# A change to a kernel

A Trainium2 kernel in raw Bass. Each change is traced through the code before it is run; then its result is given, and at the end why.

## The inputs

From the reference program:

~~~python
kernel_name = 'mk_gnn_ffn_d1_gnn_r8_dd4e93'
~~~

The reference program's inputs, by name, type and shape:

~~~text
x: float32 [6250, 256]
src: int32 [100000]
dst: int32 [100000]
edge_weight: float32 [100000]
L0_gnn_W1: float32 [256, 256]
L0_gnn_b1: float32 [256]
L0_gnn_W2: float32 [256, 256]
L0_gnn_b2: float32 [256]
L0_gnn_gamma: float32 [256]
L0_gnn_beta: float32 [256]
L0_ffn_gate_w: float32 [256, 8]
L0_ffn_gate_b: float32 [8]
L0_ffn_W1: float32 [8, 256, 512]
L0_ffn_b1: float32 [8, 512]
L0_ffn_W2: float32 [8, 512, 256]
L0_ffn_b2: float32 [8, 256]
~~~

## The kernel

This version passes the check below. Parts that the changes do not touch are left out, as marked.

~~~python
from contextlib import ExitStack, contextmanager
import concourse.bass as bass
from concourse import mybir
F32 = mybir.dt.float32
I32 = mybir.dt.int32
BF16 = mybir.dt.bfloat16
ALU = mybir.AluOpType
ACT = mybir.ActivationFunctionType
AX_X = mybir.AxisListType.X
P = 128
CH = 7
GT = 14
OH = 8
WIN = 448
DG = 18
NB = 5
STEP = 50
BW = 448
RW = 256
HALO = 48
MAXIN = 40
DQ = 7
KEY = 8192
ASLOTS = 7
XSLOTS = 8
XLEAD = 6
SLACK = 80
SCALED = 3
HOTS = 3
LN_EPS = 1e-05
BN_EPS = 1e-05
class Chain:
    def __init__(self, eng, sem):
        self.eng, self.sem, self.n, self.steps = eng, sem, 0, 0
    def __call__(self, ins):
        ins.then_inc(self.sem, 1)
        self.n, self.steps = self.n + 1, self.steps + 1
        self.eng.wait_ge(self.sem, self.n)
    @contextmanager
    def loop(self, count, steps):
        base, before = self.n, self.steps
        with self.eng.Fori(0, count) as i:
            self.n = i * steps + base
            yield i
            assert self.steps - before == steps, (self.steps - before, steps)
        self.n = base + steps * count
def gnn_ffn(nc, x, src, dst, edge_weight, g_W1, g_b1, g_W2, g_b2, g_gamma, g_beta,
            gate_w, gate_b, e_W1, e_b1, e_W2, e_b2, out):
    N, D = x.shape
    E = src.shape[0]
    NX, _, H = e_W1.shape
    KC = D // P
    HC = H // P
    NT = -(-N // P)
    TAIL = N - (NT - 1) * P
    NP = NT * P
    NCH = NT // CH
    ET = -(-E // (P * 2 * GT)) * 2 * GT
    NG = ET // GT
    RB = -(-(ET + 2 * GT) // P)
    EC = RB * P
    EFULL = E // P // P
    EROWS = E // P - EFULL * P
    EREST = E - (EFULL * P + EROWS) * P
    NW = NP // WIN
    FT = (2 * N + NX * (P - 1)) // P
    assert NT == NCH * CH and NP == NW * WIN and EFULL == RB - 1 and ET % (2 * OH) == 0 and KC == 2
    DT = DG * GT
    DR = DT * P // RW
    CELLS = NB * NP * BW
    UNITS = NB * NT
    PACE = GT * P * N // E
    GG = NG - DG
    assert NG % (2 * DQ) == 0 and DQ * GT * P <= 2 * GT * D + 2 * GT * P + ASLOTS * BW
    RH = HALO + RW + HALO
    HW = RW // 2
    assert HW == P
    BLOCKS = [(b * STEP, (b + 1) * STEP if b < NB - 1 else DT) for b in range(NB)]
# ... lines 79 to 81 left out
    pairs = nc.dram_tensor("pair_weights", (CELLS + DT * P, 1), F32, kind="Internal").ap()
    y_tab = [nc.dram_tensor(f"conv{n}_rows", (NP, D), F32, kind="Internal").ap() for n in range(2)]
    rows_x = nc.dram_tensor("rows_for_experts", (NP + P, D + 4), F32, kind="Internal").ap()
    with ExitStack() as ctx:
        def sb(name, cols, dt=F32):
            return ctx.enter_context(nc.sbuf_tensor(name, [P, cols], dt))
        def sem(name):
            return ctx.enter_context(nc.semaphore(name))
        X = sb("X", NT * D)
        ACC = sb("ACC", KC * NP)
        arena = sb("arena", NX * (KC * H + HC * D))
        acc = ACC[:, :].rearrange("p (c n) -> p c n", c=KC)
        edge_row = [arena[:, n * EC:(n + 1) * EC] for n in range(8)]
        src_row, dst_row, w_row = edge_row[0].bitcast(I32), edge_row[1].bitcast(I32), edge_row[2]
# ... lines 96 to 98 left out
        G = arena[:, 0:at]
        S = arena[:, at:at + 2 * GT * P]
# ... lines 101 to 116 left out
        LO = arena[:, at:at + 2 * OH * P]
        at += 2 * OH * P
        HI = arena[:, at:at + 2 * OH * NT]
# ... lines 120 to 122 left out
        def early(cols, dt=F32):
            nonlocal at
            n = cols if dt == F32 else cols // 2
            at += n
            return ACC[:, at - n:at].bitcast(dt) if dt != F32 else ACC[:, at - n:at]
# ... lines 128 to 145 left out
        def late(cols, dt=F32):
            nonlocal at
            n = -(-cols // 2) if dt == BF16 else cols
            at += n
            a = ACC[:, at - n:at]
            return a if dt == F32 else a.bitcast(dt)[:, 0:cols]
        DX = D + 4
        T8 = NT * NX
        XN = late(2 * CH * DX)
        PAD = 32 * NX
# ... lines 156 to 198 left out
        gw = sb("gw", KC * NX)
        b1g, b2g, gam, bet = [sb(n, D) for n in ("b1g", "b2g", "gam", "bet")]
        gb = sb("gb", NX)
        b2e = sb("b2e", NX * D)
        b1e = sb("b1e", NX * HC)
        deg, dinv, mask, rstd, nmr, sc, nb = [sb(n, NT) for n in ("deg", "dinv", "mask", "rstd", "nmr", "sc", "nb")]
        ln = sb("ln", 2 * D)
        mean_b, scale_b = sb("mean_b", D), sb("scale_b", D)
        b1rows, sd_b = ln, ln[:, 0:D]
        z_sum, sq_sum = tmp[:, 0:D], tmp[:, D:2 * D]
        shift_b, b2_shifted = scale_b, mean_b
        cell_i, cell_w = mean_b[:, 0:DT].bitcast(I32), scale_b[:, 0:DT]
        red, cw1, cw2 = sb("red", NT), sb("cw1", NT), sb("cw2", NT)
        nmean, ssq = sb("nmean", NT), red
# ... lines 213 to 219 left out
        NC = NX + 1
        gate_mean = sb("gate_mean", KC * NC)
        squares = [G[:, 4 * KC * H + n * D:4 * KC * H + (n + 1) * D] for n in range(12)]
        psum = ctx.enter_context(nc.psum_tensor("psum", [P, 8, 512], F32))
        def bank(b, cols, n=1):
            return psum[:, b:b + n, :].rearrange("p b f -> p (b f)")[:, 0:cols]
# ... lines 226 to 231 left out
        dve_chain, act_chain = sem("dve_chain"), sem("act_chain")
        edge_f, edges_turned = sem("edge_f"), sem("edges_turned")
        dstT_set, base_bc, bad_set, bad_sum, flag_set = [sem(n) for n in ("dstT_set", "base_bc", "bad_set", "bad_sum", "flag_set")]
        b1_turned = sem("b1_turned")
        oh_free, hi_ready, deg_done = sem("oh_free"), sem("hi_ready"), sem("deg_done")
        var_set, sd_set, sc_set = sem("var_set"), sem("sd_set"), sem("sc_set")
        lob_ready, deg_summed, deg_spread, deg_turned = [sem(n) for n in ("lob_ready", "deg_summed", "deg_spread", "deg_turned")]
        moments_set, y_ready, y0_act, y0_dve = [sem(n) for n in ("moments_set", "y_ready", "y0_act", "y0_dve")]
        self_turned, self_added = sem("self_turned"), sem("self_added")
        ld_rows, cells_at = sem("ld_rows"), sem("cells_at")
        pairs_summed, pairs_turned, cells_set = sem("pairs_summed"), sem("pairs_turned"), sem("cells_set")
        filled = [sem(f"filled{n}") for n in range(NB)]
        paired = [sem(f"paired{n}") for n in range(NB)]
        a_in = [sem(f"a_in{n}") for n in range(ASLOTS)]
        early_in = [sem(f"early_in{n}") for n in range(3)]
        dense_used, dense_added = sem("dense_used"), sem("dense_added")
        y_stored = [sem(f"y_stored{n}") for n in range(2)]
        gathered = [sem(f"gathered{n}") for n in range(GT)]
        sum_copied, sum_turned = sem("sum_copied"), sem("sum_turned")
        s_ready, summed, added, agg_done = sem("s_ready"), sem("summed"), sem("added"), sem("agg_done")
        gen_staged, gen_turn, gen_gathered = sem("gen_staged"), sem("gen_turn"), sem("gen_gathered")
        sem_gen_chain, fast_chain = sem("gen_chain"), sem("fast_chain")
        gen_s, gen_summed, gen_added = sem("gen_s"), sem("gen_summed"), sem("gen_added")
        lin_done, lin_used = sem("lin_done"), sem("lin_used")
        src_ready = sem("src_ready")
        z_added = sem("z_added")
        sum_done, sq_ready, sq_used = sem("sum_done"), sem("sq_ready"), sem("sq_used")
        first_mean, shift_set, bn_set = sem("first_mean"), sem("shift_set"), sem("bn_set")
        ln_ready, lb_ready, lb_used = [sem(n) for n in ("ln_ready", "lb_ready", "lb_used")]
        squared = sem("squared")
        n_turned, n_copied, logit_done = [sem(n) for n in ("n_turned", "n_copied", "logit_done")]
        lmax_set, exp_done = sem("lmax_set"), sem("exp_done")
        member_set, rank_done = sem("member_set"), sem("rank_done")
        xn_ready, choice_set, choice_in = sem("xn_ready"), sem("choice_set"), sem("choice_in")
        xn_stored = [sem(f"xn_stored{n}") for n in range(2)]
        total_set, iota7_set = sem("total_set"), sem("iota7_set")
        hot_ready, hot_used, slots_done = sem("hot_ready"), sem("hot_used"), sem("slots_done")
        hot_at, hot_place, hot_tile = sem("hot_at"), sem("hot_place"), sem("hot_tile")
        slots_set, row_weights, yb_ready = [
            sem(n) for n in ("slots_set", "row_weights", "yb_ready")]
        may_add = sem("may_add")
        added_out = [sem(f"added_out{n}") for n in range(4)]
        xs_in = [sem(f"xs_in{n}") for n in range(XSLOTS // 2)]
        w1_in = [sem(f"w1_in{n}") for n in range(4)]
        f_turned, f_copied, h_done, h_act, o_done, ys_ready = [sem(n) for n in ("f_turned", "f_copied", "h_done", "h_act", "o_done", "ys_ready")]
        LOADS = 9
        ROW_LOADS = 8
        BEFORE, EARLY = (49, 8), 21
        assert EARLY <= BEFORE[0] and NT % ASLOTS == 0 and (UNITS - EARLY) % ASLOTS == 0
        SETS = -(-NT // 4)
        PER_GROUP = ((15, 2), (27, 4))
        TURN_LAG = 3
        LINEARS, LINEAR_STEP = (6, 4), (2, 3)
        assert EARLY == len(early_at) * ASLOTS
        def units_of(layer):
            n, plan = BEFORE[layer], []
            for g in range(GG):
                up, per = PER_GROUP[layer]
                m = min(BEFORE[layer] + (g + 1) * up // per, UNITS) - n if g < GG - 1 else UNITS - n
                plan.append((n, m))
                n += m
            return plan
        def finished(g):
            return NT if g == NG else max(0, min(NT, (PACE * g - SLACK) // P))
        def blocks_under(t):
            starts = [lo // GT for lo, _ in BLOCKS]
            under = [b for b, g in enumerate(starts)
                     if PACE * g - SLACK < P * (t + 1) and PACE * (g + 1) + SLACK + BW > P * t]
            return under[-1] + 1 if under else 0
# ... lines 301 to 321 left out
        FINISH = [finish_of(layer) for layer in range(2)]
        SLOT_CH = [(NCH + 1) // 2, NCH // 2]
        LAST_STORES = ((0, 4), (4, 2), (6, 1))
        def stored(n, layer):
            more = len(LAST_STORES) - 1 if layer == 1 and n == (NCH - 1) % 2 else 0
            return 16 * (SLOT_CH[n] * (layer + 1) + more)
        FFN_TURNS = (FT - 2) // XSLOTS
        Y_DVE = 4
        SUM_TURN = 2
        def sliding(row, at, n, step, width):
            a = row[:, at:at + 1]
            return bass.AP(a.tensor, a.offset, [a.ap[0], [step, n], [1, width]])
        def by_eights(eng, step):
            for j in range(XSLOTS):
                step(j, j)
            with eng.Fori(1, FFN_TURNS) as i:
                for u in range(XSLOTS):
                    step(i * XSLOTS + u, u)
            for j in range(XSLOTS * FFN_TURNS, FT):
                step(j, j % XSLOTS)
        def slot(n):
            return ring[:, n * D:(n + 1) * D]
        def turned(j):
            return bank((0, 1, 3, 4, 5, 6, 7)[j], D)
        def hot_parts(c):
            rows = slice(c * CH, (c + 1) * CH)
            at = hot_hi[c % HOTS].rearrange("p (n t) -> p n t", t=CH)
            node = hot_node[c % HOTS].rearrange("p (k n t) -> p k n t", t=CH, k=2)
            return rows, at, node
        def rows_of(table, c, tiles=CH):
            return table[bass.ds(c * (CH * P), tiles * P), :].rearrange("(t p) d -> p t d", p=P)
        def tile3(ap, n=CH):
            return ap.rearrange("p (t d) -> p t d", t=n)
        with nc.Block() as block:
            @block.sync
            def _(sp):
# ... lines 358 to 368 left out
                for a, r in ((src, src_h), (dst, dst_h)):
                    rows = a[0:(DR + 1) * RW].rearrange("(p e) -> p e", e=RW)
                    sp.dma_start(r[0:DR, HALO:HALO + RW], rows[0:DR, :]).then_inc(ld_rows, 16)
                    sp.dma_start(r[0:DR, HALO + RW:RH], rows[1:DR + 1, 0:HALO]).then_inc(ld_rows, 16)
                    sp.dma_start(r[1:DR, 0:HALO], rows[0:DR - 1, RW - HALO:RW]).then_inc(ld_rows, 16)
                rows = edge_weight[0:DR * RW].rearrange("(p e) -> p e", e=RW)
                sp.dma_start(w_h[0:DR, HALO:HALO + RW], rows).then_inc(ld_rows, 16)
                sp.dma_start(w_h[0:DR - 1, HALO + RW:RH], rows[1:DR, 0:HALO]).then_inc(ld_rows, 16)
                def load_x():
                    for c in range(NCH):
                        if c < NCH - 1:
                            sp.dma_start(tile3(X[:, c * CH * D:(c + 1) * CH * D]), rows_of(x, c)).then_inc(ld_x[c], 16)
                        else:
                            t0 = (NT - 1) * D
                            sp.dma_start(tile3(X[:, c * CH * D:t0], CH - 1), rows_of(x, c, CH - 1)).then_inc(ld_x[c], 16)
                            sp.dma_start(X[0:TAIL, t0:t0 + D], x[(NT - 1) * P:N, :]).then_inc(ld_x[c], 16)
                for b in range(NB):
                    if b == 1:
                        load_x()
                    sp.dma_start(pairs[b * NP * BW:(b + 1) * NP * BW, :].rearrange("(p r c) o -> p r (c o)", p=P, c=BW // 2),
                                 zeros[:, 0:BW // 2].unsqueeze(1).broadcast_to([P, NP * 2 // P, BW // 2])).then_inc(filled[b], 16)
                sp.dma_start(rows_x[NP:NP + P, 0:D], zeros[:, :]).then_inc(spare_zeroed, 16)
                sp.dma_start(rows_x[NP:NP + P, D:DX], zeros[:, 0:DX - D]).then_inc(spare_zeroed, 16)
                sp.wait_ge(flag_set, 1)
                general = sp.value_load(flag_i[0:1, 0:1], min_val=0, max_val=1)
                def load_early():
                    for q in range(EARLY // ASLOTS):
                        n = q * ASLOTS
                        if n % NT == 0:
                            sp.wait_ge(paired[n // NT], 16 * (BLOCKS[n // NT][1] - BLOCKS[n // NT][0]))
                        sp.dma_start(early_at[q][:, 0:ASLOTS * BW].rearrange("p (u c) -> p u c", c=BW),
                                     pairs[n * P * BW:(n + ASLOTS) * P * BW, :].rearrange("(u p c) o -> p u (c o)", p=P, c=BW)
                                     ).then_inc(early_in[q], 16)
                def load_pairs(layer):
                    for n in range((EARLY, 0)[layer], UNITS):
                        m = layer * UNITS + n
                        u = m % ASLOTS
                        if layer == 0 and n % NT == 0:
                            sp.wait_ge(paired[n // NT], 16 * (BLOCKS[n // NT][1] - BLOCKS[n // NT][0]))
                        sp.wait_ge(dense_used, m - ASLOTS + 1)
                        sp.dma_start(A_in[:, u * BW:(u + 1) * BW],
                                     pairs[n * P * BW:(n + 1) * P * BW, :].rearrange("(p c) o -> p (c o)", c=BW)
                                     ).then_inc(a_in[u], 16)
# ... lines 412 to 436 left out
                for c in range(NCH):
                    sp.wait_ge(lb_used, c + 1)
                    if c < NCH - 1:
                        sp.dma_start(rows_of(out, c), tile3(X[:, c * CH * D:(c + 1) * CH * D])).then_inc(total_set, 16)
# ... lines 441 to 449 left out
                def first_weights(n):
                    e = sp.value_load(texp_i[0:1, n:n + 1], min_val=0, max_val=NX - 1)
                    if n >= 4:
                        sp.wait_ge(h_done, n - 3)
                    sp.dma_start(w1s[:, n % 4 * KC * H:(n % 4 + 1) * KC * H].rearrange("p (c h) -> p c h", c=KC),
                                 e_W1[bass.ds(e, 1), :, :].rearrange("e (c p) h -> p (e c) h", p=P)).then_inc(w1_in[n % 4], 16)
# ... lines 456 to 463 left out
            def _(pool):
# ... lines 465 to 487 left out
                def take_turn(sem_turn, n, at=0):
                    pool.wait_ge(sem_turn, n)
                    g.tensor_tensor(turns[:, at:at + 1], zeros[:, 0:1], zeros[:, 1:2], ALU.add).then_inc(sem_turn, 1)
# ... lines 491 to 499 left out
                            for r in range(BLOCKS[b][0] // 2, BLOCKS[b][1] // 2):
                                t = h * DR + r
                                pool.indirect_dma_start(pairs, bass.IndirectOffsetOnAxis(cell_i[:, t:t + 1], 0),
                                                        cell_w[:, t:t + 1], None).then_inc(paired[b], 16)
                pool.wait_ge(src_ready, 1)
                pool.wait_ge(sc_set, 1)
                for layer in range(2):
                    for n in range(2):
                        pool.wait_ge(y_stored[n], stored(n, layer))
                    with pool.If(general == 0):
                        for k in range(GG):
                            if k >= 2:
                                pool.wait_ge(summed, GG * layer + k - 1)
                            elif layer == 0 and k == 1:
                                pool.wait_ge(dense_used, ASLOTS)
                            for j in range(GT):
                                n, t = k % 2 * GT + j, (DG + k) * GT + j
                                pool.indirect_dma_start(
                                    G[:, n * D:(n + 1) * D], None, y_tab[layer],
                                    bass.IndirectOffsetOnAxis(srcT[:, t:t + 1], 0)).then_inc(gathered[n // 2], 16)
                    with pool.Else():
                        with pool.Fori(0, ET) as i:
                            pool.wait_ge(gen_staged, i + (ET * layer + 1))
                            take_turn(gen_turn, i + (ET * layer + 1))
                            pool.indirect_dma_start(
                                G[:, 0:D], None, y_tab[layer],
                                bass.IndirectOffsetOnAxis(gstg[:, 0:1], 0)).then_inc(gen_gathered, 16)
                pool.wait_ge(bn_set, 1)
                for c in range(NCH):
                    for t in range(c * CH, c * CH + SCALED if c else 0):
                        rows = acc[:, :, t * P:(t + 1) * P]
                        g.tensor_tensor(rows, rows, scale_b[:, :].rearrange("p (c n) -> p c n", c=KC),
                                        ALU.mult).then_inc(lb_ready, 1)
                    for j in range(CH):
                        pool.wait_ge(ln_ready, c * CH + j + 1)
                        a = slot(c % 2 * CH + j)
                        g.tensor_tensor(a, a, bet[:, :], ALU.add).then_inc(lb_ready, 1)
                pool.wait_ge(logit_done, 1)
                g.iota(iota7.rearrange("p (n t) -> p n t", t=CH), [[1, P], [0, CH]], base=0, channel_multiplier=0,
                       allow_small_or_imprecise_dtypes=True)
                g.iota(tile_b.rearrange("p (k t) -> p k t", k=2), [[0, 2], [1, NT]], base=1, channel_multiplier=0,
                       allow_small_or_imprecise_dtypes=True).then_inc(iota7_set, 1)
                pool.wait_ge(choice_set, 1)
                for c in range(NCH):
                    if c >= 2:
                        pool.wait_ge(xn_stored[c % 2], 16 * (c // 2))
                    g.tensor_copy(tile3(XN[:, (c % 2) * CH * DX:(c % 2 + 1) * CH * DX])[:, :, D:DX],
                                  choice[:, 4 * CH * c:4 * CH * (c + 1)].rearrange("p (t k) -> p t k", k=4)
                                  ).then_inc(choice_in, 1)
                pool.wait_ge(choice_set, 2)
                chain(g.tensor_scalar(texp_f[:, :], tile_at[:, :], endx[:, 0:1], None, ALU.is_ge))
                for e in range(1, NX - 1):
                    chain(g.tensor_scalar(tile_past[:, :], tile_at[:, :], endx[:, e:e + 1], None, ALU.is_ge))
                    chain(g.tensor_tensor(texp_f[:, :], texp_f[:, :], tile_past[:, :], ALU.add))
                g.tensor_copy(texp_i[:, :], texp_f[:, :]).then_inc(b1_turned, 1)
                for n in range(2):
                    pool.wait_ge(xn_stored[n], 16 * SLOT_CH[n])
                pool.wait_ge(spare_zeroed, 32)
                pool.wait_ge(total_set, 16 * (NCH + 1))
                def gather(n):
                    u = n % XSLOTS
                    if n >= XSLOTS:
                        pool.wait_ge(f_turned, n - XSLOTS + 1)
                        pool.wait_ge(row_weights, (n - XSLOTS) * 3 + 2)
                    pool.indirect_dma_start(xs[:, u * DX:(u + 1) * DX], None, rows_x,
                                            bass.IndirectOffsetOnAxis(slot_i[:, n:n + 1], 0)).then_inc(xs_in[u // 2], 16)
                def scatter_add(n):
                    u = n % 4
                    pool.wait_ge(ys_ready, n + 1)
                    if n >= 1:
                        other = pool.value_load(gate_i[0:1, n:n + 1], min_val=0, max_val=16)
                    for earlier in range(max(0, n - 3), n):
                        pool.wait_ge(added_out[earlier % 4], other + 16 * (earlier // 4) + 16)
                    if n >= 1:
                        pool.sem_inc(may_add, 1)
                    pool.indirect_dma_start(out, bass.IndirectOffsetOnAxis(slot_i[:, n:n + 1], 0),
                                            ys[:, u * D:(u + 1) * D], None, bounds_check=N - 1, oob_is_err=False,
                                            compute_op=ALU.add).then_inc(added_out[u], 16)
# ... lines 578 to 591 left out
            def _(act):
# ... lines 593 to 598 left out
                act.dma_start(gw[:, :].rearrange("p (c e) -> p c e", c=KC),
                              gate_w.rearrange("(c p) e -> p c e", p=P)).then_inc(ld_const, 16)
                for to, row in ((b1g, g_b1), (b2g, g_b2), (gam, g_gamma), (bet, g_beta), (gb, gate_b)):
                    act.dma_start(to[:, :], row.partition_broadcast(P)).then_inc(ld_const, 16)
                act.dma_start(b2e[:, :], e_b2.rearrange("e d -> (e d)").partition_broadcast(P)).then_inc(ld_const, 16)
# ... lines 604 to 625 left out
                def relu(i):
                    t = FINISH[0][0][i]
                    act.wait_ge(lin_used, i + 1)
                    a.activation(X[:, t * D:(t + 1) * D], tmp[:, (i % 2) * D:(i % 2 + 1) * D], ACT.Relu,
                                 scale=dinv[:, t:t + 1]).then_inc(y_ready, 1)
                def square(i):
                    t = FINISH[1][0][i]
                    if i == 0:
                        act.wait_ge(shift_set, 1)
                    act.wait_ge(lin_used, NT + i + 1)
                    if i >= 2:
                        act.wait_ge(sq_used, i - 1)
                    a.activation(ln[:, (i % 2) * D:(i % 2 + 1) * D].rearrange("p (c n) -> p c n", c=KC),
                                 acc[:, :, t * P:(t + 1) * P], ACT.Square).then_inc(sq_ready, 1)
                def copy_sum(layer, k):
                    act.wait_ge(summed, GG * layer + k + 1)
                    if GG * layer + k >= 2:
                        act.wait_ge(sum_turned, GG * layer + k - 1)
                    a.activation(sum_rows[:, k % 2 * D:(k % 2 + 1) * D], bank(2 * (k % 2), D),
                                 ACT.Copy).then_inc(sum_copied, 1)
# ... lines 646 to 665 left out
                def norm_x(c):
                    act.wait_ge(ld_x[c], 80 if c == NCH - 1 else 32)
                    if c >= 2:
                        act.wait_ge(lb_used, c - 1)
                    for j in range(CH):
                        q = c * CH + j
                        a.activation(slot(c % 2 * CH + j), X[:, q * D:(q + 1) * D], ACT.Identity,
                                     bias=nmr[:, q:q + 1], scale=rstd[:, q:q + 1]).then_inc(ln_ready, 1)
                def copy_turned(c):
                    for j in range(CH):
                        q = c * CH + j
                        act.wait_ge(n_turned, q + 1)
                        a.activation(acc[:, :, q * P:(q + 1) * P], turned(j).rearrange("p (c n) -> p c n", c=KC),
                                     ACT.Copy).then_inc(n_copied, 1)
                act.wait_ge(agg_done, 2)
                norm_x(0)
                act.wait_ge(var_set, 3)
                a.activation(sd_b, scale_b[:, :], ACT.Sqrt).then_inc(sd_set, 1)
                norm_x(1)
                for c in range(NCH):
                    act.wait_ge(lb_used, c + 1)
                    if c + 2 < NCH:
                        norm_x(c + 2)
# ... lines 689 to 701 left out
                def expert_rows(c):
                    if c >= 2:
                        act.wait_ge(xn_stored[c % 2], 16 * (c // 2))
                    for j in range(CH):
                        n, t = (c % 2) * CH + j, CH * c + j
                        a.activation(XN[:, n * DX:n * DX + D], X[:, t * D:(t + 1) * D], ACT.Identity,
                                     bias=nmr[:, t:t + 1], scale=rstd[:, t:t + 1]).then_inc(xn_ready, 1)
                def places(c):
                    _, at, node = hot_parts(c)
                    act.wait_ge(hot_at, c + 1)
                    a.activation(node[:, 0], at, ACT.Copy,
                                 scale=place[:, 0:1]).then_inc(hot_place, 1)
                for c in range(NCH - 2):
                    expert_rows(c)
                for c in range(2 * NCH):
                    places(c)
                    if c in (2, 5):
                        expert_rows(NCH - 2 + c // 3)
                def gelu(j, slot):
                    e = act.value_load(texp_i[0:1, bass.ds(j, 1)], min_val=0, max_val=NX - 1)
                    act.wait_ge(h_done, j + 1)
                    if not isinstance(j, int) or j >= 1:
                        act.wait_ge(o_done, j)
                    for c in range(HC):
                        ins = a.activation(hT[:, slot * H + c * P:slot * H + (c + 1) * P],
                                           psum[:, 2 + slot, c * P:(c + 1) * P], ACT.Gelu,
                                           bias=b1e[:, bass.ds(e * HC + c, 1)])
                    ins.then_inc(h_act, 1)
                def ffn_step(j, u):
                    if not isinstance(j, int) or j + 1 < FT:
                        gelu(j + 1, (u + 1) % 2)
                    act.wait_ge(yb_ready, j + 1)
                    y = u % 4
                    if not isinstance(j, int):
                        act.wait_ge(added_out[y], (j - y) * 4 + 16)
                    elif j >= 4:
                        act.wait_ge(added_out[y], j // 4 * 16 + 16)
                    a.activation(ys[:, y * D:(y + 1) * D], yb[:, (u % 2) * D:(u % 2 + 1) * D], ACT.Copy,
                                 scale=wcol[:, y:y + 1]).then_inc(ys_ready, 1)
# ... lines 741 to 744 left out
            def _(dve):
# ... lines 746 to 814 left out
                SPAN = HALO + HW
# ... lines 816 to 819 left out
                def by_half(ap, h):
                    return ap.rearrange("p (r h) -> p h r", h=2)[:, h]
# ... lines 822 to 945 left out
                def take_self(layer, n, t, b):
                    dve.wait_ge(self_turned, NT * layer + n + 1)
                    v.tensor_copy(acc[:, :, t * P:(t + 1) * P],
                                  bank(b + n % 2, D).rearrange("p (c n) -> p c n", c=KC)).then_inc(self_added, 1)
                def finish(layer, i):
                    t, n = FINISH[layer][0][i], NT * layer + i
                    out_rows = acc[:, :, t * P:(t + 1) * P]
                    dve.wait_ge(lin_done, n + 1)
                    if layer == 0:
# ... lines 955 to 973 left out
                def add_square(i):
                    dve.wait_ge(sq_ready, i + 1)
                    sq = ln[:, (i % 2) * D:(i % 2 + 1) * D]
                    if i == 0:
                        v.tensor_copy(sq_sum, sq).then_inc(sq_used, 1)
                    else:
                        dve.wait_ge(sq_used, i)
                        v.tensor_tensor(sq_sum, sq_sum, sq, ALU.add).then_inc(sq_used, 1)
                def set_shift(chain):
                    t = FINISH[1][0][0]
                    rows = acc[:, :, t * P:(t + 1) * P]
                    dve.wait_ge(first_mean, 1)
                    chain(v.tensor_scalar(shift_b[:, :], bank(4 + (NT + 1) % 2, D), 1.0 / P, None, ALU.mult))
                    v.tensor_tensor(b2_shifted[:, :], b2g[:, :], shift_b[:, :], ALU.subtract)
                    chain(v.tensor_tensor(rows, rows, shift_b[:, :].rearrange("p (c n) -> p c n", c=KC), ALU.subtract))
                    v.tensor_copy(z_sum.rearrange("p (c n) -> p c n", c=KC), rows).then_inc(z_added, 1)
                    v.tensor_copy(dscr[:, :], zeros[:, 0:1]).then_inc(shift_set, 1)
                def finish_rest(layer, first, chain):
                    for i in range(first, NT):
                        if layer == 1 and i == 1:
                            set_shift(chain)
                        finish(layer, i)
                    if layer == 0:
                        for i in range(NT - TURN_LAG, NT):
                            take_self(1, i, FINISH[0][0][i], 6)
                    else:
                        add_square(NT - 1)
                def aggregate(layer):
                    if layer == 0:
                        for n in range(SETS):
                            dve.wait_ge(self_turned, min(4 * n + 4, NT))
                            for t in range(4 * n, min(4 * n + 4, NT), 2):
                                m = min(2, NT - t)
                                v.tensor_copy(acc[:, :, t * P:(t + m) * P].rearrange("p c (t n) -> p c t n", n=P),
                                              bank(t // 2 % 6, m * D).rearrange("p (t c n) -> p c t n", c=KC, n=P)
                                              ).then_inc(self_added, m)
                    dve.wait_ge(self_added, NT * (layer + 1))
                    with dve.If(general == 0):
                        def build(k):
                            for j in range(GT):
                                n, t = k % 2 * GT + j, (DG + k) * GT + j
                                v.tensor_scalar(S[:, n * P:(n + 1) * P], iota[:, 0:P], dst_rel[:, t:t + 1],
                                                wT[:, t:t + 1], ALU.is_equal, ALU.mult).then_inc(s_ready, 1)
                        def base_of(k):
                            return dve.value_load(base_i[0:1, k:k + 1], min_val=0, max_val=NP - P)
                        def add_block(b):
                            at = dve.value_load(block_i[0:1, b:b + 1], min_val=0, max_val=NP - BW)
                            dve.wait_ge(dense_used, UNITS * layer + (b + 1) * NT)
                            dve.wait_ge(added, GG * layer + so_far[0])
                            dve.wait_ge(dense_added, NB * layer + b)
                            a = acc[:, :, bass.ds(at, BW)]
                            v.tensor_tensor(a, a, psum[:, 6:8, 0:BW], ALU.add).then_inc(dense_added, 1)
                            so_far[1] += 1
                        def add_group(k):
                            at = base_of(DG + k)
                            dve.wait_ge(sum_turned, GG * layer + k + 1)
                            dve.wait_ge(added, GG * layer + k)
                            dve.wait_ge(dense_added, NB * layer + so_far[1])
                            a = acc[:, :, bass.ds(at, P)]
                            v.tensor_tensor(a, a, bank(2 * (k % 2) + 1, D).rearrange("p (c n) -> p c n", c=KC),
                                            ALU.add).then_inc(added, 1)
                            so_far[0] += 1
# ... lines 1036 to 1057 left out
                    with dve.Else():
                        with gen_chain.loop(ET, 1) as i:
                            v.tensor_copy(gstg[:, 0:1], srcT[:, bass.ds(i, 1)]).then_inc(gen_staged, 1)
                            gen_chain(v.tensor_scalar(dcol[:, :], offs[:, :], dstT[:, bass.ds(i, 1)], None, ALU.add))
                            for w in range(NW):
                                v.tensor_scalar(S[:, 0:WIN], iota[:, :], dcol[:, w:w + 1], wT[:, bass.ds(i, 1)],
                                                ALU.is_equal, ALU.mult).then_inc(gen_s, 1)
                                dve.wait_ge(gen_summed, i * NW + (ET * NW * layer + w + 1))
                                dve.wait_ge(gen_added, i * NW + (ET * NW * layer + w + 1))
                                a = acc[:, :, w * WIN:(w + 1) * WIN]
                                v.tensor_tensor(a, a, psum[:, 0:2, 0:WIN], ALU.add).then_inc(gen_added, 1)
                        dve.wait_ge(gen_added, 1 + ET * NW * (layer + 1))
                        v.memset(dscr[:, :], 0.0).then_inc(agg_done, 1)
                        finish_rest(layer, 0, gen_chain)
                aggregate(0)
                aggregate(1)
                dve.wait_ge(sum_done, 2)
                chain(v.tensor_scalar(mean_b[:, :], bank(6, D), 1.0 / N, None, ALU.mult))
                chain(v.tensor_tensor(scale_b[:, :], mean_b[:, :], mean_b[:, :], ALU.mult))
                chain(v.scalar_tensor_tensor(out=scale_b[:, :], in0=bank(7, D), scalar=1.0 / N, in1=scale_b[:, :],
                                             op0=ALU.mult, op1=ALU.subtract))
                chain(v.tensor_scalar(scale_b[:, :], scale_b[:, :], 0.0, BN_EPS, ALU.max, ALU.add))
                v.tensor_copy(dscr[:, :], zeros[:, 0:1]).then_inc(var_set, 1)
                dve.wait_ge(sd_set, 3)
                chain(v.reciprocal(scale_b[:, :], sd_b))
                chain(v.tensor_tensor(scale_b[:, :], scale_b[:, :], gam[:, :], ALU.mult))
                chain(v.tensor_tensor(mean_b[:, :], mean_b[:, :], scale_b[:, :], ALU.mult))
                v.tensor_tensor(bet[:, :], bet[:, :], mean_b[:, :], ALU.subtract).then_inc(bn_set, 1)
                for c in range(NCH):
                    n0 = c % 2 * CH * D
                    l3 = tile3(ring[:, n0:n0 + CH * D])
                    conv = [acc[:, k, c * CH * P:(c + 1) * CH * P].rearrange("p (t n) -> p t n", n=P) for k in range(KC)]
                    own = SCALED if c else 0
                    for k in range(KC):
                        ins = v.tensor_tensor(conv[k][:, own:], conv[k][:, own:], scale_b[:, k * P:(k + 1) * P].unsqueeze(1).broadcast_to(
                            [P, CH - own, P]), ALU.mult)
                    chain(ins)
                    dve.wait_ge(lb_ready, CH * (c + 1) + SCALED * c)
                    for k in range(KC):
                        ins = v.tensor_tensor(l3[:, :, k * P:(k + 1) * P], l3[:, :, k * P:(k + 1) * P], conv[k], ALU.add)
                    chain(ins)
                    xc = X[:, c * CH * D:(c + 1) * CH * D]
                    v.scalar_tensor_tensor(out=xc, in0=ring[:, n0:n0 + CH * D], scalar=0.0, in1=xc,
                                           op0=ALU.max, op1=ALU.add).then_inc(lb_used, 1)
                chain(v.tensor_scalar(keep_row[:, :], not_pad[:, 0:1], 1.0, None, ALU.add))
                def by_tile(ap):
                    return ap[:, :].rearrange("p (t e) -> p t e", e=NX)
                def per_tile(ap):
                    return ap[:, :].unsqueeze(2).broadcast_to([P, NT, NX])
                def per_expert(ap):
                    return ap[:, :].unsqueeze(1).broadcast_to([P, NT, NX])
                def tt(o, i0, i1, op):
                    chain(v.tensor_tensor(o, i0, i1, op))
                for j in range(CH):
                    q = (NCH - 1) * CH + j
                    dve.wait_ge(n_turned, q + 1)
                    v.tensor_copy(acc[:, :, q * P:(q + 1) * P], turned(j).rearrange("p (c n) -> p c n", c=KC)
                                  ).then_inc(n_copied, 1)
                dve.wait_ge(squared, NT)
                dve.wait_ge(logit_done, 1)
                gated = bank(2, NT * NC).rearrange("p (t e) -> p t e", e=NC)
                chain(v.tensor_copy(nmr[:, :], gated[:, :, NX]))
                tt(mask[:, :], nmr[:, :], nmr[:, :], ALU.mult)
                chain(v.scalar_tensor_tensor(out=rstd[:, :], in0=ssq[:, :], scalar=1.0 / D, in1=mask[:, :],
                                             op0=ALU.mult, op1=ALU.subtract))
# ... lines 1123 to 1182 left out
                no_tile = pos.rearrange("p (k t) -> p k t", k=2)[:, :, NT - 1]
                chain(v.scalar_tensor_tensor(out=no_tile, in0=not_pad[:, 0:1].broadcast_to([P, 2]), scalar=float(-2 ** 20),
                                             in1=no_tile, op0=ALU.mult, op1=ALU.add))
                chain(v.tensor_copy(pos_i, pos[:, :]))
# ... lines 1187 to 1192 left out
                for c in range(2 * NCH):
                    if c >= HOTS:
                        dve.wait_ge(hot_used, c - HOTS + 1)
                    rows, at, node = hot_parts(c)
                    by_slot = iota7.rearrange("p (n t) -> p n t", t=CH)
                    v.tensor_tensor(at, by_slot[:, 0:FT], pos_hi[:, rows].unsqueeze(1).broadcast_to([P, FT, CH]),
                                    ALU.is_equal).then_inc(hot_at, 1)
                    v.tensor_tensor(hot_lo[c % HOTS].rearrange("p (n t) -> p n t", t=CH), by_slot,
                                    pos_lo[:, rows].unsqueeze(1).broadcast_to([P, P, CH]), ALU.is_equal).then_inc(hot_ready, 1)
                    dve.wait_ge(hot_at, c + 1)
                    v.tensor_tensor(node[:, 1], at, tile_b[:, rows].unsqueeze(1).broadcast_to([P, FT, CH]),
                                    ALU.mult).then_inc(hot_tile, 1)
                dve.wait_ge(slots_done, 1)
# ... lines 1206 to 1215 left out
                def expert_of(j):
                    return dve.value_load(texp_i[0:1, bass.ds(j, 1)], min_val=0, max_val=NX - 1)
# ... lines 1218 to 1232 left out
                def ffn_step(j, u):
                    static = isinstance(j, int)
                    if not static or j + 2 < FT:
                        take_in(j + 2, (u + 2) % XSLOTS)
                    e = expert_of(j)
                    dve.wait_ge(o_done, j + 2)
                    if not static or j >= 2:
                        dve.wait_ge(ys_ready, j - 1)
                    v.tensor_tensor(yb[:, (u % 2) * D:(u % 2 + 1) * D], bank(4 + u % 2, D),
                                    b2e[:, bass.ds(e * D, D)], ALU.add).then_inc(yb_ready, 1)
# ... lines 1243 to 1246 left out
            def _(pe):
                m = nc.tensor
                pe.sem_inc(o_done, 1)
                pe.wait_ge(consts_set, 1)
                def turn_edges(n, rows):
                    for b in range(RB):
                        ins = m.transpose(bank(2 * n, EC, 2)[:, b * P:(b + 1) * P], rows[:, b * P:(b + 1) * P], ident[:, :])
                    ins.then_inc(edges_turned, 1)
                pe.wait_ge(edge_f, 1)
# ... lines 1256 to 1267 left out
                for h in range(2):
                    pe.wait_ge(pairs_summed, h + 1)
                    for x, rows in enumerate((had_f[0:DR, :], wsum[0:DR, :])):
                        ins = m.transpose(bank(h, 2 * DR)[:, x * DR:(x + 1) * DR], rows[:, h * P:(h + 1) * P],
                                          ident[0:DR, 0:DR])
                    ins.then_inc(pairs_turned, 1)
# ... lines 1274 to 1308 left out
                def turn_self(layer, n, t, b):
                    pe.wait_ge(y_ready, n + 1)
                    if n >= 2:
                        pe.wait_ge(self_added, NT * layer + n - 1)
                    for k in range(KC):
                        ins = m.transpose(bank(b + n % 2, D)[:, k * P:(k + 1) * P],
                                          X[:, t * D + k * P:t * D + (k + 1) * P], ident[:, :])
                    ins.then_inc(self_turned, 1)
                def linear(layer, i):
                    t, n, W = FINISH[layer][0][i], NT * layer + i, (W1g, W2g)[layer]
                    if n >= 2:
                        pe.wait_ge(lin_used, n - 1)
                    if layer == 1 and i == 1:
                        pe.wait_ge(shift_set, 1)
                    for k in range(KC):
                        ins = m.matmul(bank(4 + n % 2, D), acc[:, k, t * P:(t + 1) * P], W[:, k * D:(k + 1) * D],
                                       start=(k == 0), stop=(k == KC - 1))
                    ins.then_inc(lin_done, 1)
                    if layer == 0 and i >= TURN_LAG:
                        turn_self(1, i - TURN_LAG, FINISH[0][0][i - TURN_LAG], 6)
                def mean_of_first():
                    t = FINISH[1][0][0]
                    pe.wait_ge(lin_used, NT + 1)
                    m.matmul(bank(4 + (NT + 1) % 2, D).rearrange("p (c n) -> p c n", c=KC), ones[:, :],
                             acc[:, :, t * P:(t + 1) * P], start=True, stop=True).then_inc(first_mean, 1)
                def linear_rest(layer, first):
                    for i in range(first, NT):
                        if layer == 1 and i == 1:
                            mean_of_first()
                        linear(layer, i)
                    if layer == 0:
                        for i in range(NT - TURN_LAG, NT):
                            turn_self(1, i, FINISH[0][0][i], 6)
                def aggregate(layer):
                    pe.wait_ge(sc_set, 1)
                    def turn_set(n):
                        if n >= 3:
                            pe.wait_ge(self_added, 4 * (n - 2))
                        for t in range(4 * n, min(4 * n + 4, NT)):
                            c, j = divmod(t, CH)
                            pe.wait_ge(y0_dve, Y_DVE * c + min(j + 1, Y_DVE))
                            pe.wait_ge(y0_act, (CH - Y_DVE) * c + max(j + 1 - Y_DVE, 0))
                            for k in range(KC):
                                ins = m.transpose(bank(t // 2 % 6, 2 * D)[:, t % 2 * D + k * P:t % 2 * D + (k + 1) * P],
                                                  X[:, t * D + k * P:t * D + (k + 1) * P], ident[:, :])
                        ins.then_inc(self_turned, min(4, NT - 4 * n))
                    with pe.If(general == 0):
                        def unit(n, table):
                            b, t = divmod(n, NT)
                            if t == 0 and b + NB * layer:
                                pe.wait_ge(dense_added, NB * layer + b)
                            for c in range(KC):
                                ins = m.matmul(bank(6 + c, BW), X[:, t * D + c * P:t * D + (c + 1) * P], table,
                                               start=(t == 0), stop=(t == NT - 1))
                            return ins
                        def dense(n, used):
                            mm = layer * UNITS + n - EARLY
                            u = mm % ASLOTS
                            pe.wait_ge(a_in[u], mm // ASLOTS * 16 + 16)
                            ins = unit(n, A_in[:, u * BW:(u + 1) * BW])
                            if used:
                                ins.then_inc(dense_used, used)
                        def turn_sum(k):
                            pe.wait_ge(sum_copied, GG * layer + k + 1)
                            if GG * layer + k >= 2:
                                pe.wait_ge(added, GG * layer + k - 1)
                            for c in range(KC):
                                at = k % 2 * D + c * P
                                ins = m.transpose(bank(2 * (k % 2) + 1, D)[:, c * P:(c + 1) * P], sum_rows[:, at:at + P],
                                                  ident[:, :])
                            ins.then_inc(sum_turned, 1)
# ... lines 1380 to 1450 left out
                def add_up(total, lhs, rhs, first=False, last=False):
                    return m.matmul(total.rearrange("p (c n) -> p c n", c=KC), lhs[:, :], rhs,
                                    start=first, stop=last, skip_group_check=True)
                def by_half(ap):
                    return ap.rearrange("p (c n) -> p c n", c=KC)
                pe.wait_ge(z_added, NT)
                add_up(acc_sum, ones, by_half(z_sum), first=True)
                add_up(acc_sum, not_pad, acc[:, :, (NT - 1) * P:NT * P], last=True).then_inc(sum_done, 1)
                pe.wait_ge(sq_used, NT)
                add_up(acc_sq, ones, by_half(sq_sum), first=True)
                add_up(acc_sq, not_pad, by_half(ln[:, ((NT - 1) % 2) * D:((NT - 1) % 2 + 1) * D]),
                       last=True).then_inc(sum_done, 1)
                def turn_normed(c, j):
                    q = c * CH + j
                    if j == 0:
                        pe.wait_ge(lb_used, c + 1)
                    if c:
                        pe.wait_ge(n_copied, q - CH + 1)
                    for k in range(KC):
                        ins = m.transpose(turned(j)[:, k * P:(k + 1) * P], X[:, q * D + k * P:q * D + (k + 1) * P], ident[:, :])
                    ins.then_inc(n_turned, 1)
                def gate(q):
                    pe.wait_ge(n_copied, q + 1)
                    for k in range(KC):
                        m.matmul(bank(2, NT * NC)[:, q * NC:(q + 1) * NC], acc[:, k, q * P:(q + 1) * P],
                                 gate_mean[:, k * NC:(k + 1) * NC], start=(k == 0), stop=(k == KC - 1))
# ... lines 1477 to 1500 left out
                def expert_of(j):
                    return pe.value_load(texp_i[0:1, bass.ds(j, 1)], min_val=0, max_val=NX - 1)
                def turn_x(j, u, turn_of_pair):
                    if u % 2 == 0:
                        pe.wait_ge(xs_in[u // 2], turn_of_pair)
                    for k in range(KC):
                        ins = m.transpose(bank(u % 2, D)[:, k * P:(k + 1) * P],
                                          xs[:, u * DX + k * P:u * DX + (k + 1) * P], ident[:, :])
                    ins.then_inc(f_turned, 1)
                def hidden(j, s, s4):
                    pe.wait_ge(w1_in[s4], j // 4 * 16 + 16 if isinstance(j, int) else (j - s4) * 4 + 16)
                    pe.wait_ge(f_copied, j + 1)
                    for c in range(HC):
                        for k in range(KC):
                            ins = m.matmul(psum[:, 2 + s, c * P:(c + 1) * P],
                                           w1s[:, s4 * KC * H + k * H + c * P:s4 * KC * H + k * H + (c + 1) * P],
                                           xsT[:, s * D + k * P:s * D + (k + 1) * P], start=(k == 0), stop=(k == KC - 1))
                    ins.then_inc(h_done, 1)
                def output(j, s, e):
                    pe.wait_ge(h_act, j + 1)
                    for c in range(HC):
                        ins = m.matmul(bank(4 + s, D), hT[:, s * H + c * P:s * H + (c + 1) * P],
                                       w2e[:, bass.ds(e * (HC * D) + c * D, D)], start=(c == 0), stop=(c == HC - 1))
                    ins.then_inc(o_done, 1)
# ... lines 1525 to 1527 left out
                def ffn_step(j, u):
                    static = isinstance(j, int)
                    e = expert_of(j)
                    if not static or j + 2 < FT:
                        into = (u + 2) % XSLOTS
                        turn_x(j + 2, into, (j + 2) // XSLOTS * 32 + 16 * min(2, FT - j - 2) if static else
                               (j - u) * (32 // XSLOTS) + 32 * ((u + 2) // XSLOTS + 1))
                    if not static or j + 1 < FT:
                        hidden(j + 1, (u + 1) % 2, (u + 1) % 4)
                    if not static or j >= 2:
                        pe.wait_ge(yb_ready, j - 1)
                    output(j, u % 2, e)
                by_eights(pe, ffn_step)
_INS = ['x', 'src', 'dst', 'edge_weight', 'L0_gnn_W1', 'L0_gnn_b1', 'L0_gnn_W2', 'L0_gnn_b2', 'L0_gnn_gamma',
        'L0_gnn_beta', 'L0_ffn_gate_w', 'L0_ffn_gate_b', 'L0_ffn_W1', 'L0_ffn_b1', 'L0_ffn_W2', 'L0_ffn_b2']
_OUTS = [((6250, 256), 'float32')]
def kernel(**inputs):
# ... lines 1545 to 1550 left out
    for name in _INS:
        a = _np.ascontiguousarray(inputs[name])
        arrays[f"in_{name}_dram"] = a
        args.append(nc.dram_tensor(f"in_{name}_dram", a.shape, _mybir.dt.from_np(a.dtype), kind="ExternalInput").ap())
    for i, (shape, dtype) in enumerate(_OUTS):
        dt = _mybir.dt.from_np(_np.dtype(dtype))
        args.append(nc.dram_tensor(f"out_{i}_dram", shape, dt, kind="ExternalOutput").ap())
# ... lines 1558 to 1561 left out
~~~

## The check

Each version is built for the chip and then run in the instruction-level simulator with its race detector on. The run must end, and the outputs must be finite and agree with the reference within bounds. A version can fail by a data race, a semaphore race, a deadlock, NaN or inf, wrong values, a read of memory that it has not written, or a refusal by the build. The simulator fills memory that was never written with NaN and refuses most reads of bytes that still belong to an earlier tile. The race detector takes semaphore waits and drains, with what follows from them, as order. Queue order serves between TensorE's matmuls and transposes, except in the row-tile case below; on another engine it does not order a compute instruction's write after an earlier compute instruction's read, whatever the distance. It also counts as data races, when nothing orders them, two engines on one PSUM bank and 32-partition quadrant, reads included; two matmuls from different row tiles of one tiling mode into one bank and quadrant; and two Pool instructions in which different Q7 cores both read or both write the same 16 partitions, the cores being counted from each operand's start partition. A wait on an engine's compute instruction covers its earlier compute instructions. Most reads of SBUF or PSUM bytes last written under another tensor's name are refused, padding included.

## Change 1, to the kernel above

~~~diff
--- before.py
+++ after.py
@@ -25,7 +25,6 @@
 XSLOTS = 8
 XLEAD = 6
 SLACK = 80
-SCALED = 3
 HOTS = 3
 LN_EPS = 1e-05
 BN_EPS = 1e-05
@@ -257,7 +256,7 @@
         z_added = sem("z_added")
         sum_done, sq_ready, sq_used = sem("sum_done"), sem("sq_ready"), sem("sq_used")
         first_mean, shift_set, bn_set = sem("first_mean"), sem("shift_set"), sem("bn_set")
-        ln_ready, lb_ready, lb_used = [sem(n) for n in ("ln_ready", "lb_ready", "lb_used")]
+        ln_ready, lb_used = [sem(n) for n in ("ln_ready", "lb_used")]
         squared = sem("squared")
         n_turned, n_copied, logit_done = [sem(n) for n in ("n_turned", "n_copied", "logit_done")]
         lmax_set, exp_done = sem("lmax_set"), sem("exp_done")
@@ -524,16 +523,6 @@
                             pool.indirect_dma_start(
                                 G[:, 0:D], None, y_tab[layer],
                                 bass.IndirectOffsetOnAxis(gstg[:, 0:1], 0)).then_inc(gen_gathered, 16)
-                pool.wait_ge(bn_set, 1)
-                for c in range(NCH):
-                    for t in range(c * CH, c * CH + SCALED if c else 0):
-                        rows = acc[:, :, t * P:(t + 1) * P]
-                        g.tensor_tensor(rows, rows, scale_b[:, :].rearrange("p (c n) -> p c n", c=KC),
-                                        ALU.mult).then_inc(lb_ready, 1)
-                    for j in range(CH):
-                        pool.wait_ge(ln_ready, c * CH + j + 1)
-                        a = slot(c % 2 * CH + j)
-                        g.tensor_tensor(a, a, bet[:, :], ALU.add).then_inc(lb_ready, 1)
                 pool.wait_ge(logit_done, 1)
                 g.iota(iota7.rearrange("p (n t) -> p n t", t=CH), [[1, P], [0, CH]], base=0, channel_multiplier=0,
                        allow_small_or_imprecise_dtypes=True)
@@ -1087,12 +1076,10 @@
                     n0 = c % 2 * CH * D
                     l3 = tile3(ring[:, n0:n0 + CH * D])
                     conv = [acc[:, k, c * CH * P:(c + 1) * CH * P].rearrange("p (t n) -> p t n", n=P) for k in range(KC)]
-                    own = SCALED if c else 0
                     for k in range(KC):
-                        ins = v.tensor_tensor(conv[k][:, own:], conv[k][:, own:], scale_b[:, k * P:(k + 1) * P].unsqueeze(1).broadcast_to(
-                            [P, CH - own, P]), ALU.mult)
-                    chain(ins)
-                    dve.wait_ge(lb_ready, CH * (c + 1) + SCALED * c)
+                        v.tensor_tensor(conv[k], conv[k], scale_b[:, k * P:(k + 1) * P].unsqueeze(1).broadcast_to([P, CH, P]), ALU.mult)
+                    dve.wait_ge(ln_ready, CH * (c + 1))
+                    chain(v.tensor_tensor(l3, l3, bet[:, :].unsqueeze(1).broadcast_to([P, CH, D]), ALU.add))
                     for k in range(KC):
                         ins = v.tensor_tensor(l3[:, :, k * P:(k + 1) * P], l3[:, :, k * P:(k + 1) * P], conv[k], ALU.add)
                     chain(ins)
~~~

### Trace

1. The diff, hunk by hunk.
- Hunk 1 removes `SCALED = 3`.
- Hunk 2 removes the semaphore `lb_ready`; `ln_ready` and `lb_used` stay.
- Hunk 3 removes a Pool block: `wait_ge(bn_set, 1)`, the scaling of some `acc` tiles by `scale_b`, the waits on `ln_ready`, the adds of `bet` into `slot(...)` of `ring`, and all `lb_ready` increments.
- Hunk 4, on DVE: the multiplies cover all of `conv[k]` and lose their `chain`; the wait becomes `ln_ready >= CH*(c+1)`; a chained add of `bet` into `l3` is new.

2. Constants. N=6250, D=256, KC=2, NT=49, CH=7, NCH=7. `n0 = c % 2 * 7 * 256` is 0 or 1792 elements. `l3` is [128, 7, 256]; `slot(n)` is `ring[:, n*256:(n+1)*256]`, so slots 0..6 and 7..13 match the two values of `n0`. `conv[k]` is [128, 7, 128], columns c*896..(c+1)*896 of half k of `acc`.

3. Are removed names still used? In the printed lines `SCALED` appears in its definition, the Pool block and the two DVE lines, all removed. `lb_ready` is the same. The parts left out (aggregate, finish, finish_of, kernel, take_in and others) cannot be checked. Among printed lines no dangling name remains.

4. Is the arithmetic the same? Before, for c=0 DVE scaled tiles 0..6 (`own=0`, Pool range `range(0, 0)` empty). For c=3 Pool scaled tiles 21..23 and DVE 24..27. Now DVE scales all seven tiles in every chunk: c=0 tiles 0..6, c=3 tiles 21..27, c=6 tiles 42..48, each once. The factor is `scale_b[:, k*P:(k+1)*P]` broadcast over tiles, which equals Pool's `(c n)` view of `scale_b`. `bet` is added once per slot through `broadcast_to([P, CH, D])`, then `conv`. The order of additions, (slot + bet) + conv, is unchanged, so the values agree.

5. Operands. `l3`, `bet`, `conv`, `scale_b` are fp32 SBUF tensors on 128 partitions starting at partition 0. The two SBUF inputs start in the same quadrant, so the quadrant hang described in the Trainium skill, "VectorE: DVE Perf Modes", does not arise. The new pattern has three dims with a zero step in the middle, the form of the `scale_b` broadcast beside it. No new memory is allocated and no PSUM is touched.

6. `ln_ready` counts. ACT's `norm_x(c)` increments once per slot, 7 per chunk, issued as `norm_x(0)`, `norm_x(1)`, then `norm_x(c+2)` in order. One engine increments it. DVE waits for 7 at c=0, 28 at c=3, 49 at c=6, and the total is 49. A value of 7(c+1) means the activations of chunks 0..c are complete, so the `bet` add reads written slots. Deadlock? `norm_x(c)` for c>=2 waits `lb_used >= c-1`, raised by DVE chunk c-2. DVE chunk c needs `norm_x(c)`, which among the DVE chunks needs only chunk c-2. `norm_x(0)` precedes the `var_set` wait and `norm_x(1)` follows the Sqrt, neither needing `lb_used`. No cycle forms.

7. Reuse of a ring half. ACT overwrites half c%2 in `norm_x(c+2)` after `lb_used >= c+1`. That increment sits on the last DVE instruction of chunk c, and a wait on an engine's compute instruction covers its earlier compute instructions, including the new `bet` add. The write after read is ordered by that wait.

8. The unchained multiplies. They write `conv[0]` and `conv[1]`, disjoint regions. The next reader is `tensor_tensor(l3[...], l3[...], conv[k], add)`. Between them stands `chain(v.tensor_tensor(l3, l3, bet...))`, which increments `dve_chain` and waits for it. That wait covers the earlier multiplies too. The read of `l3` by the `conv` adds is ordered by the same wait. The final `scalar_tensor_tensor` follows `chain(ins)`. These accesses are closed.

The reads of `acc` and `scale_b` by the multiplies: `scale_b` was last written in `chain(... scale_b, gam, mult)`, waited on by DVE itself. `acc` tiles were written by DVE in `finish` and read by ACT `square` and PE. `add_square` waits `sq_ready`, and `dve.wait_ge(sum_done, 2)` covers PE's earlier matmuls. Tiles formerly scaled by Pool were ordered through `bn_set`, which came after these same DVE waits, so DVE holds that order directly.

9. The new read of `bet` on DVE. The last writer is
`v.tensor_tensor(bet[:, :], bet[:, :], mean_b[:, :], ALU.subtract).then_inc(bn_set, 1)`,
which is not inside `chain`. Before the change its only reader was Pool, behind `pool.wait_ge(bn_set, 1)`. That wait goes with hunk 3, and no printed line waits on `bn_set` any more.

The DVE stream at c=0 is now: write `bet`; multiply `conv[0]`; multiply `conv[1]`; `wait_ge(ln_ready, 7)`; add reading `bet`. Does any wait cover the write? The two multiplies carry no increment and no wait, since hunk 4 removed `chain(ins)` there. `ln_ready >= 7` comes from `norm_x(0)`, whose waits are `agg_done >= 2` and `ld_x[0]`. `agg_done` is raised inside `aggregate(1)`, long before the `bet` write, so nothing follows from it for that write. The `chain` on the add waits after the add, not before it.

Does queue order serve? The Trainium skill, "VectorE: DVE Perf Modes", states that a same-engine read after write is not made safe by the pipeline drain and that the compiler treats it as needing a semaphore. It also reports that one intervening DVE op removed the stale read in measurements, and two intervene here. On the chip the value would probably be right. The check says that the race detector takes waits and drains as order, and names queue order as serving between TensorE's matmuls and transposes, except in the row-tile case. It spells out the write-after-read case for other engines and does not spell out read after write at a distance of three. No semaphore edge joins the write of `bet` and its first read at c=0. For c>=1 the chain waits of chunk 0 cover it.

10. Other waits lost on Pool. The block held `bn_set` and `ln_ready` waits. Pool's next line is `pool.wait_ge(logit_done, 1)`. PE's `gate` follows `n_copied`, which follows `n_turned` and `lb_used`, so `logit_done` lies after those events; its increment line is left out. The iotas stay behind it. The chain count on DVE stays at two per chunk and is computed by `Chain` itself.

11. Between chunks on DVE. The last instruction of chunk c reads ring half c%2 and writes `X`. Chunk c+1 writes other `acc` columns and the other ring half. Chunk c+2's `bet` add rewrites half c%2 after the chain waits of chunk c+1, which cover that read.

12. Weighing. Counts, values, operands and ring reuse all close. One access stays open: the read of `bet` at c=0 has no wait on the instruction that writes it, on every schedule, because both the `bn_set` waiter and the intermediate `chain` were removed. The open question is whether the detector accepts two intervening instructions as order; if it does, the version passes. By the rule that waits and drains are the order, the forecast is a data race on `bet` in SBUF at the first chunk.

Verdict before the run: it fails with a data race (chance of passing: 27 in 100).

### Result

The version failed with a data race.

~~~text
RaceCondition: Single-core race (core 0)
READ(bet) without proper synchronization with prior op WRITE(bet) which is DVE instruction #1790, but this READ is only synchronized with DVE instructions through #1789.
Prior Instruction I-16986 : DVE TensorTensor wait:S[dve_chain]>=115 out=[dt.float32@bet_set:[[256, 128], [1, 256]]] in=[dt.float32@bet_set:[[256, 128], [1, 256]], dt.float32@mean_b_set:[[256, 128], [1, 256]]] op=AluOpType.subtract  update:S[bn_set]++1
Current Instruction I-16990 : DVE TensorTensor wait:S[ln_ready]>=7 out=[dt.float32@edge_cols_set:[[3584, 128], [1, 1792]]] in=[dt.float32@edge_cols_set:[[3584, 128], [1, 1792]], dt.float32@bet_set:[[256, 128], [0, 7], [1, 256]]] op=AluOpType.add  update:S[dve_chain]++1
~~~

## Trying a fix

Step 9 of the trace found this fault. The message's WRITE(bet) is DVE instruction #1790, which carries `bn_set`. The READ, the add waiting for `ln_ready` at 7, covers DVE only through #1789. A DVE wait on `bn_set` at 1 supplies the missing order.

~~~diff
--- before.py
+++ after.py
@@ -1073,4 +1073,5 @@
                 chain(v.tensor_tensor(mean_b[:, :], mean_b[:, :], scale_b[:, :], ALU.mult))
                 v.tensor_tensor(bet[:, :], bet[:, :], mean_b[:, :], ALU.subtract).then_inc(bn_set, 1)
+                dve.wait_ge(bn_set, 1)
                 for c in range(NCH):
                     n0 = c % 2 * CH * D
~~~

The single `bn_set` increment sits on the instruction that writes `bet`, so waiting for 1 right after it orders every later read. The increment needs nothing from behind the wait, so no deadlock arises, and the `dve_chain` counts stay as they are. The remaining risk is a second race in left-out lines that the first one hid, such as memory once ordered through Pool. That risk looks small. Chance of passing: 91 in 100.

The patched version passed the check.

The run confirms that a DVE wait on the writer's own increment closes the race and that no other fault shows in the simulator; the patched version was not run on a chip. The patch cures the fault and keeps the whole change. It gives up the chance for the `conv[k]` multiplies of the first chunk to be issued before the write of `bet` completes. The wait could also stand just before the `ln_ready` wait.

## Why change 1 failed

The deciding rule comes from the check: on DVE a read after a write needs a wait or drain that covers the write, and intervening instructions in the queue are not order. Before the change `pool.wait_ge(bn_set, 1)` protected the read of `bet`. For the chip, the Trainium skill, "VectorE: DVE Perf Modes", calls an unsynchronized same-engine read after write unsafe, yet measured one intervening DVE op removing the stale read, so the outcome there is open.

The trace in hindsight. The forecast was right. Step 9 decided it: it named the write, the lost waiter, the removed `chain(ins)` and the first read. The result settles the doubt of steps 9 and 12, since the detector did not accept two intervening DVE instructions as order. The pass of the patched version agrees, in the simulator, with the counts of step 6 and the ring reuse of step 7. Step 3 could not check left-out lines, step 8 rested on the partly printed `finish`, and step 10 on the unprinted `logit_done` increment. Step 9's "probably be right" on the chip stays untested.

To carry over. When a read moves from another engine onto the engine that writes the operand, check that some wait or drain between the write and the first read covers that write. The race detector does not take intervening DVE instructions as order.
